# A change to a kernel

A Trainium2 kernel in raw Bass. Each change is traced through the code before it is run; then its result is given, and at the end why.

## The inputs

From the reference program:

~~~python
kernel_name = 'mk_decoder_preln_d2_seqx_r8_c05b1f'
~~~

The reference program's inputs, by name, type and shape:

~~~text
x: float32 [4, 256, 256]
ctx_512: float32 [4, 256, 64]
L0_attn_log_decay: float32 [16]
L0_attn_Wq: float32 [256, 256]
L0_attn_Wk: float32 [256, 256]
L0_attn_Wv: float32 [256, 256]
L0_attn_Wo: float32 [256, 256]
L0_attn_Wg1: float32 [256, 16]
L0_attn_Wg2: float32 [16, 256]
L0_attn_norm_w: float32 [256]
L0_xattn_W: float32 [1, 128]
L0_xattn_b: float32 [1]
L0_ffn_gate_w: float32 [16, 256]
L0_ffn_w1: float32 [16, 352, 256]
L0_ffn_w2: float32 [16, 256, 176]
L0_ffn_shared_w1: float32 [704, 256]
L0_ffn_shared_w2: float32 [256, 352]
L1_attn_wq: float32 [256, 256]
L1_attn_wk: float32 [256, 256]
L1_attn_wv: float32 [256, 256]
L1_attn_wo: float32 [256, 256]
L1_xattn_Wq: float32 [2048, 256]
L1_xattn_w_kc_q: float32 [16, 128, 192]
L1_xattn_w_kc_kv: float32 [16, 128, 64]
L1_xattn_W_qr: float32 [16, 192, 64]
L1_xattn_W_kr: float32 [16, 64, 64]
L1_xattn_Wo: float32 [256, 2048]
L1_ffn_gate_w: float32 [16, 256]
L1_ffn_w13: float32 [16, 352, 256]
L1_ffn_w2: float32 [16, 256, 176]
L1_ffn_sw13: float32 [704, 256]
L1_ffn_sw2: float32 [256, 352]
~~~

## The kernel

This version passes the check below. Parts that the changes do not touch are left out, as marked.

~~~python
from contextlib import ExitStack
import numpy as np
import concourse.bass as bass
from concourse import mybir
F32 = mybir.dt.float32
F32R = mybir.dt.float32r
BF16 = mybir.dt.bfloat16
ALU = mybir.AluOpType
ACT = mybir.ActivationFunctionType
AX = mybir.AxisListType.X
P = 128
D = 256
NB, SEQ = 4, 256
TILES = NB * SEQ // P
KD = D // P
# ... lines 16 to 26 left out
XH, XK, XQ, XR, XC = 16, 128, 192, 64, 64
GROUPS = XH // 4
# ... lines 29 to 35 left out
XP, XPACK = pack_layout()
# ... lines 37 to 53 left out
def build(nc, d, out):
    with ExitStack() as ctx:
# ... lines 56 to 61 left out
        ps = ctx.enter_context(nc.psum_tensor("ps", [P, 8, 512], F32))
# ... lines 63 to 73 left out
        def k(name):
            a, b = CONST[name]
            return cst[:, a:b]
        ident = k("ident")
# ... lines 78 to 98 left out
            og = sb("og", [P, 2, 2, SEQ], c=phase)
            on = sb("on", [P, 2, SEQ], c=phase)
# ... lines 101 to 149 left out
        with phase:
# ... lines 151 to 156 left out
            merged_o = sb("merged_o", [P, GROUPS, 2, D], c=phase)
# ... lines 158 to 166 left out
            wx = sb("wx", [P, 2, XPACK], c=phase)
            kvc = sb("kvc", [P, 2, NB, SEQ], c=phase)
        kvT = wqkv0[:, 0:2, :, :].rearrange("p a k d -> p (a k d)").rearrange("p (b s) -> p b s", b=NB)
        kv_tok = wqkv0[:, 2, :, :].rearrange("p k d -> p (k d)").rearrange("p (t c) -> p t c", t=TILES)
# ... lines 171 to 176 left out
        wq_loaded, wkv_loaded, wg_loaded, wo_loaded, w1_loaded, xb_loaded, xb_b_loaded = map(
            sem, ("wq_loaded", "wkv_loaded", "wg_loaded", "wo_loaded", "w1_loaded", "xb_loaded", "xb_b_loaded"))
        x_done, x_part = sem("x_done"), sem("x_part")
        norm_stats, norm_var, norm_ln, norm_rstd, norm_done = map(sem, ("norm_stats", "norm_var", "norm_ln", "norm_rstd", "norm_done"))
        eps_ready = sem("eps_ready")
        setup_v = sem("setup_v")
        dt_exp = sem("dt_exp")
        dt_ready = sem("dt_ready")
# ... lines 185 to 191 stand in the diff
            sem, ("pe_o", "og_ready", "sq_ready", "pe_ss", "rms_ready", "rec_ready", "on_ready", "pe_out"))
        pe_xb, pe_xa, xa_ready, xsig_ready, xsig_scaled, xb_part = map(sem, ("pe_xb", "pe_xa", "xa_ready", "xsig_ready", "xsig_scaled", "xb_part"))
        out_done = sem("out_done")
        wx_in = [sem(f"wx_in{u}") for u in range(2)]
        cx_in, kvc_in = sem("cx_in"), sem("kvc_in")
        (x_zeroed, kv_products, kv_rotated, pe_kv_tokens, kv_tokens_copied, pe_merged_q, merged_q_copied, pe_merged_s, merged_s_copied, pe_merged_o, merged_o_copied, pe_latent, rope_products, latent_rotated, pe_operand, operand_hi, pe_xscores, xmax_done,
         probs_scaled, pe_probs_t, probs_t_by_vector, probs_t_by_scalar, operand_lo, kv_hi, kv_lo, xprobs_done, pe_contexts, sums_inverted, contexts_copied, pe_xout) = map(sem, (
# ... lines 199 to 219 left out
        HALVES = 2 * NB
        STEPS = 3 * HALVES
        def step_scores(n):
            return ps[:, 4 + 2 * (n % 2):6 + 2 * (n % 2), :]
        def by_group(tile, b, half, m):
# ... lines 225 to 231 stand in the diff
        XB_BANK = (1, 3)
        XA_BANK = 7
# ... lines 234 to 242 left out
        UNITS = NB * GROUPS
        TILE_ORDER = (1, 0, 2)
        def xscore_bank(ab):
            return 3 + ab
# ... lines 247 to 252 stand in the diff
            return FIRST_ORDER[u] if isinstance(i, int) and i == 0 else (u // 2, u % 2)
        def next_split(i, last, u):
# ... lines 255 to 269 left out
        def _(sp):
# ... lines 271 to 289 left out
            for l in range(2):
# ... lines 291 to 304 left out
                if l == 0:
                    sp.wait_ge(x_done, 8 * 3)
                    for hg in range(2):
                        sp.dma_start(wx[:, hg, :], d["wx"][hg, :, :]).then_inc(wx_in[hg], 16)
                    sp.dma_start(kvc[:, :, :, :], d["kvc"]).then_inc(kvc_in, 16)
                    sp.wait_ge(x_done, 8 * 4)
                    kv_tables = CX["coskv"][0]
                    sp.dma_start(cx[:, 0:kv_tables], d["cx"][:, 0:kv_tables]).then_inc(cx_in, 16)
                    sp.dma_start(cx[:, kv_tables:], d["cx"][:, kv_tables:]).then_inc(kvc_in, 16)
                    for hg in range(2, GROUPS):
                        sp.wait_ge(merged_o_copied, hg - 1)
                        sp.dma_start(wx[:, hg % 2, :], d["wx"][hg, :, :]).then_inc(wx_in[hg % 2], 16)
            of = out.rearrange("b n d -> (b n) d").rearrange("(t p) d -> p t d", p=P)
            for b in range(NB):
                sp.wait_ge(x_done, 8 * 5 + 2 * b + 2)
                sp.dma_start(of[:, 2 * b:2 * b + 2, :], X[:, 2 * b:2 * b + 2, :]).then_inc(out_done, 16)
            sp.wait_ge(out_done, 16 * NB)
        @block.vector
        def _(v):
            def norm(n, b):
                norm_statistics(n, b)
                normalise(n, b)
            def norm_statistics(n, b):
# ... lines 328 to 340 left out
            def normalise(n, b):
                v.wait_ge(norm_rstd, norm_seq(n, b) + 1)
                for t in (2 * b, 2 * b + 1):
                    v.tensor_scalar(xn[:, t, :], X[:, t, :], mv[:, t, 0:1], rstd[:, t:t + 1],
                                    ALU.subtract, ALU.mult).then_inc(norm_done, 1)
            def flat(x):
                return x.rearrange("p m s -> p (m s)")
            def project1(b, j):
# ... lines 349 to 357 left out
            def reciprocals(b):
                v.wait_ge(p_done, STEPS + 6 * b + 6)
                v.reciprocal(prec_q[:, :], psum_q[:, b % 2, :]).then_inc(rec_ready, 1)
            def spread_reciprocals(b):
                v.wait_ge(rec_ready, NB + b + 1)
                if b >= 1:
                    v.wait_ge(pe_ss, NB + b)
                v.tensor_copy(prec_r[:, :, :], prec_q[:, :].unsqueeze(2).to_broadcast([P, 32, HD])).then_inc(spread_ready, 1)
            def scaled(l, b):
                if b >= 1:
                    v.wait_ge(pe_out, NB * l + b)
                if l == 0:
# ... lines 370 to 372 left out
                    for m in range(2):
                        v.scalar_tensor_tensor(on[:, m, :], og[:, b % 2, m, :], normw[:, m:m + 1], rrec[:, m, :], ALU.mult, ALU.mult).then_inc(on_ready, 1)
# ... lines 375 to 381 stand in the diff
                    v.tensor_tensor(X[:, 2 * b + t, :], X[:, 2 * b + t, :], ps[:, out_bank(l, b), 256 * t:256 * t + 256], ALU.add).then_inc(
                        x_done if l else x_part, 1)
# ... lines 384 to 388 left out
            def decayed(n):
                v.wait_ge(pe_s, n + 1)
                b, half, k = n // 6, n // 3 % 2, n % 3
# ... lines 392 to 397 left out
            def row_max(n):
                v.wait_ge(pe_s, STEPS + n + 1)
                heads = 4 if n % 3 == 0 else 2
                v.tensor_reduce(nm[:, n % 2, 0:2 * heads].rearrange("p (i h) -> p i h", h=heads), step_scores(n).rearrange("p i (h s) -> p i h s", h=heads),
                                AX, ALU.max, negate=True).then_inc(max_done, 1)
            def copy_transposed(n):
                v.wait_ge(pe_ta, n + 1)
                b, half, k = n // 6, n // 3 % 2, n % 3
                if k == 0:
                    v.tensor_copy(P0[:, b % 2, 8 * half:8 * half + 4, 0:128], ps[:, 2, :].rearrange("p (h q) -> p h q", h=4)).then_inc(ta_copied, 1)
                else:
                    v.tensor_copy(by_group(P0, b, half, k - 1)[:, :, :, 128:256], ps[:, 2, :].rearrange("p (i e q) -> p i e q", i=2, e=2)).then_inc(ta_copied, 1)
            def attention0():
# ... lines 411 to 456 left out
                normalise(2, NB - 1)
            def attention1():
# ... lines 459 to 488 stand in the diff
                    v.tensor_tensor(token_half(1, kk, hf), ps[:, 2 * kk + hf, :], token_half(0, kk, hf).bitcast(F32), ALU.subtract).then_inc(xt_lo, 1)
            def weight(l, n, u, gate):
                v.wait_ge(pe_up_part[l], n + 1)
                v.tensor_tensor(weighted_h[:, u % 2, :], ps[:, 5 + u % 2, :], gate[:, u % 2, :], ALU.mult).then_inc(weighted[l], 1)
# ... lines 493 to 501 left out
            def experts(l):
# ... lines 503 to 509 left out
                for i, last in blocks(v):
                    for u in range(2 * RING):
# ... lines 512 to 514 left out
                        slot, hf = half_chunk(i, last, u)
# ... lines 516 to 589 left out
            def split_lo(l, c, slot):
                v.wait_ge(w_hi[l], c + 1)
                v.tensor_tensor(wlo[:, slot, :], raw[:, slot, :], whi[:, slot, :].bitcast(F32), ALU.subtract).then_inc(w_lo[l], 1)
            def cross():
                v.wait_ge(x_done, 8 * 4)
                def rope(w, j):
# ... lines 596 to 602 left out
                for hg in range(GROUPS):
# ... lines 604 to 608 left out
                    for part in range(2):
                        v.wait_ge(pe_merged_s, 2 * hg + part + 1)
                        for piece, j, e in ((0, 0, 0), (0, 0, 1), (1, 1, 0), (2, 1, 1), (3, 2, 0), (3, 2, 1)):
                            col = XC * ((j + e) % 2)
                            v.tensor_scalar(merged_s[:, hg, part, piece, col:col + XC], ps[:, 4 + part, 128 * j + XC * e:128 * j + XC * e + XC],
                                            gm[:, j, e:e + 1], None, ALU.mult).then_inc(merged_s_copied, 1)
                    if hg == 2:
                        v.wait_ge(kvc_in, 32)
                        for j, tab in enumerate(("coskv", "sinkv")):
                            v.tensor_tensor(kvc[:, j, :, :], kvc[:, j, :, :], kx(tab).unsqueeze(1).to_broadcast([P, NB, SEQ]), ALU.mult).then_inc(kv_products, 1)
# ... lines 619 to 625 stand in the diff
                                    ALU.subtract).then_inc(operand_lo, 1)
                def row_max(w, st):
                    v.wait_ge(pe_xscores, 2 * w + st + 1)
                    for ab in range(2):
                        v.tensor_reduce(neg_max[:, st, ab, :], ps[:, xscore_bank(ab), :].rearrange("p (e s) -> p e s", e=2),
                                        AX, ALU.max, negate=True).then_inc(xmax_done, 1)
# ... lines 632 to 639 left out
                def copy_transposed(w, lt):
                    v.wait_ge(pe_probs_t, 4 * w + 2 * lt + 2)
                    v.tensor_copy(probs_t[:, 1, lt, :], ps[:, turned_bank(1), :]).then_inc(probs_t_by_vector, 1)
                def add_output(b):
                    v.wait_ge(pe_xout, GROUPS * (b + 1))
                    for t in range(2):
                        v.tensor_tensor(X[:, 2 * b + t, :], X[:, 2 * b + t, :], ps[:, 7, 256 * t:256 * t + 256], ALU.add).then_inc(x_done, 1)
                    norm_statistics(5, b)
                v.wait_ge(kv_hi, 1)
                v.tensor_tensor(kvl[:, :, :], kvT[:, :, :], kvh[:, :, :].bitcast(F32), ALU.subtract).then_inc(kv_lo, 1)
                for w in range(UNITS):
                    more = w + 1 < UNITS
# ... lines 652 to 681 stand in the diff
                router_probabilities(1, 0)
                act_low(1, 0, 0)
# ... lines 684 to 701 left out
        def _(a):
            def norm(n, b):
                if n == 0 and b == 0:
                    a.wait_ge(eps_ready, 2)
                a.wait_ge(norm_var, 2 * norm_seq(n, b) + 2)
                a.activation(lnvar[:, 2 * b:2 * b + 2], mv[:, 2 * b:2 * b + 2, 1], ACT.Ln, bias=epsc[:, 0:1]).then_inc(norm_ln, 1)
                a.wait_ge(norm_ln, norm_seq(n, b) + 1)
                a.activation(rstd[:, 2 * b:2 * b + 2], lnvar[:, 2 * b:2 * b + 2], ACT.Exp, scale=-0.5).then_inc(norm_rstd, 1)
# ... lines 710 to 812 left out
            def attention1():
                transposed_tokens(NB, 0)
                norm(3, 2)
                for b in range(NB):
# ... lines 817 to 821 left out
                    for st in range(2):
                        a.activation(value_columns(2 * b + st), ps[:, 6, 256 * st:256 * st + 256].rearrange("p (h e) -> p h e", h=HEADS),
# ... lines 824 to 851 stand in the diff
            def probabilities(n):
                b, half, k = n // 6, n // 3 % 2, n % 3
# ... lines 854 to 864 left out
            def copy_transposed(n):
                a.wait_ge(pe_tb, n + 1)
                b, half, k = n // 6, n // 3 % 2, n % 3
                if k == 0:
                    a.activation(P0[:, b % 2, 8 * half + 4:8 * half + 8, 0:128], ps[:, 3, :].rearrange("p (h q) -> p h q", h=4), ACT.Copy).then_inc(tb_copied, 1)
                else:
                    a.activation(by_group(P1, b, half, k - 1), ps[:, 3, :].rearrange("p (i e q) -> p i e q", i=2, e=2), ACT.Copy).then_inc(tb_copied, 1)
# ... lines 872 to 874 left out
            def tokens_high(l, hf):
                for kk in range(KD):
                    a.wait_ge(pe_ffn_xt, 4 * l + 2 * hf + kk + 1)
                    a.activation(token_half(0, kk, hf), ps[:, 2 * kk + hf, :], ACT.Copy).then_inc(xt_hi, 1)
            def copy_logits(l, hf):
                a.wait_ge(pe_logits, 2 * l + hf + 1)
                a.activation(logits_t[:, 128 * hf:128 * hf + 128], ps[:, router_bank(l, hf), 256:384], ACT.Copy).then_inc(logits_copied, 1)
            def logit_exponentials(l, hf):
                a.wait_ge(logits_shifted, 2 * l + hf + 1)
                a.activation(exp_logits[:, 4 * hf:4 * hf + 4, :], logits_s[:, 4 * hf:4 * hf + 4, :], ACT.Exp).then_inc(logits_exp, 1)
# ... lines 885 to 925 left out
            def copy_experts(l, hf):
                a.wait_ge(pe_down[l], 2 * CHUNKS - RING * (1 - hf))
                for mt in range(2):
# ... lines 929 to 941 stand in the diff
                a.activation(kvh[:, :, :], kvT[:, :, :], ACT.Copy).then_inc(kv_hi, 1)
                def exponentials(w, st):
                    if w >= 1:
                        a.wait_ge(sums_inverted, 2 * (w - 1) + st + 1)
                    for ab in range(2):
                        a.wait_ge(xmax_done, 4 * w + 2 * st + ab + 1)
# ... lines 948 to 951 left out
                def copy_transposed(w, lt):
                    a.wait_ge(pe_probs_t, 4 * w + 2 * lt + 1)
                    a.activation(probs_t[:, 0, lt, :], ps[:, turned_bank(0), :], ACT.Copy).then_inc(probs_t_by_scalar, 1)
# ... lines 955 to 957 left out
                for w in range(UNITS):
# ... lines 959 to 967 left out
                        contexts(w - 1)
                    if w % GROUPS == 1 and w > 1:
# ... lines 970 to 983 stand in the diff
                act_high(1, 0, 0)
                silu(1, 2, 2)
# ... lines 986 to 1028 left out
        def _(pe):
            def mm(o, l, r, start, stop):
                return pe.matmul(o, l, r, start=start, stop=stop, skip_group_check=True)
# ... lines 1032 to 1096 left out
            def output(l, b):
                for m in range(2):
                    pe.wait_ge(on_ready, 2 * (NB * l + b) + m + 1)
                    for t in range(2):
                        last = mm(ps[:, out_bank(l, b), 256 * t:256 * t + 256], on[:, m, 128 * t:128 * t + 128], wo[:, l, m, :], m + t == 0, m == 1)
                last.then_inc(pe_out, 1)
            def scores_by_key(n):
                b, half, k = n // 6, n // 3 % 2, n % 3
# ... lines 1105 to 1108 left out
                for h in range(heads):
                    m, e = divmod(h, 2) if k == 0 else (k - 1, h)
                    kk = (kE, kO)[e]
                    for i in range(2):
# ... lines 1113 to 1115 left out
                        else:
                            last = mm(by_head[:, i, h, :], kk[r, b, m, 0:128], qT[r, b, m, :], True, True)
                last.then_inc(pe_s, 1)
# ... lines 1119 to 1131 stand in the diff
                if n >= 2:
                    pe.wait_ge(p_done, STEPS + n - 1)
                heads = 4 if k == 0 else 2
# ... lines 1135 to 1137 left out
                for h in range(heads):
                    m, e = divmod(h, 2) if k == 0 else (k - 1, h)
                    kk = (kE, kO)[e]
# ... lines 1141 to 1160 left out
            def mixed_probabilities(b, quarter):
                st, m = divmod(quarter, 2)
                if quarter == 0:
                    pe.wait_ge(ta_copied, 6 * b + 6)
                    pe.wait_ge(tb_copied, 6 * b + 6)
                    if b >= 1:
                        pe.wait_ge(og_ready, NB + b)
# ... lines 1168 to 1170 left out
                                  (P0 if st == 0 else P1)[:, b % 2, 4 * g + 2 * m + e, :], st + m + e == 0, st + e == 2)
                if quarter == 3:
# ... lines 1173 to 1184 stand in the diff
                pe.wait_ge(xb_loaded, 16 * 2)
                links()
# ... lines 1187 to 1255 left out
            def attention1():
# ... lines 1257 to 1259 left out
                def query_or_key(b, j):
                    if b >= 2:
                        pe.wait_ge(rope_done, 6 * (b - 2) + 3 * j + 3)
                    tokens(1, rope_bank(b, j), j, b).then_inc(pe_f, 1)
                for b in range(NB):
# ... lines 1265 to 1267 left out
                    if b >= 1:
                        pe.wait_ge(v_ready, 2 * (NB + b))
                    tokens(1, 6, 2, b).then_inc(pe_v, 1)
                    if b < NB - 1:
                        for j in range(2):
                            query_or_key(b, j)
# ... lines 1274 to 1314 stand in the diff
                if (l, hf) == (1, 0):
                    pe.wait_ge(rope_products, 6 * UNITS)
# ... lines 1317 to 1323 left out
            def router_logits(l, hf):
# ... lines 1325 to 1335 left out
            def logits_by_token(l, hf):
                pe.wait_ge(logits_copied, 2 * l + hf + 1)
                pe.transpose(ps[:, router_bank(l, hf), 0:128], logits_t[:, 128 * hf:128 * hf + 128], ident).then_inc(pe_logits_tok, 1)
# ... lines 1339 to 1358 left out
            def gate_half(l, n, i, last, u):
                slot, hf = half_chunk(i, last, u)
                pe.wait_ge(w_lo[l], i * RING + slot + 1)
                if not isinstance(n, int) or n >= EARLY:
                    pe.wait_ge(silu_done[l], n)
                three(gate_bank(n), slot, 0, hf).then_inc(pe_gate_part[l], 1)
            def up_half(l, n, i, last, u):
                slot, hf = half_chunk(i, last, u)
# ... lines 1367 to 1369 left out
            def down_half(l, n, i, last, u):
                slot, hf = half_chunk(i, last, u)
# ... lines 1372 to 1406 left out
            def y_tokens(l, hf):
                pe.wait_ge(y_copied, 4 * l + 2 * hf + 2)
                for t in range(4 * hf, 4 * hf + 4):
                    for mt in range(2):
                        last = pe.transpose(ps[:, y_bank(t), 256 * (t % 2) + 128 * mt:256 * (t % 2) + 128 * mt + 128],
# ... lines 1412 to 1421 stand in the diff
                    if n >= 2:
                        pe.wait_ge(rope_products, 2 * (n - 2) + 2)
                    for part in range(2):
                        for kk in range(KD):
# ... lines 1426 to 1458 stand in the diff
                    for kk in range(KD):
                        for t in range(2):
                            last = pe.transpose(ps[:, 7, 256 * kk + 128 * t:256 * kk + 128 * t + 128], xn[:, 2 * b + t, 128 * kk:128 * kk + 128], ident)
                    last.then_inc(pe_xt, 1)
                    if hg == 1:
                        pe.wait_ge(xt_ready, 8 + 1)
                        pe.wait_ge(merged_q_copied, 8)
# ... lines 1466 to 1477 stand in the diff
                    if w >= 1:
                        pe.wait_ge(operand_lo, w)
                    group = w % GROUPS
                    for part in range(2):
                        for pair in range(2):
                            half = slice(64 * (1 - pair), 64 * (1 - pair) + 64)
                            mm(ps[half, 2, 256 * pair:256 * pair + 256], merged_s[:, group, part, 1 + pair, half], latent_rot[:, 1, part, :], part == 0, False)
                    for pair in range(2):
                        pe.wait_ge(latent_rotated, 6 * w + 4 + 2 * pair)
                        for part in range(2):
                            last = mm(ps[:, 2, 256 * pair:256 * pair + 256], merged_s[:, group, part, 3 * pair, :], latent_rot[:, 2 * pair, part, :], False, part == 1)
                    last.then_inc(pe_operand, 1)
# ... lines 1490 to 1495 stand in the diff
                    if 2 * w + st >= 1:
                        pe.wait_ge(xprobs_done, 2 * w + st)
                    for pair in range(2):
                        for i, (t, kv) in enumerate(((tSh, kvh), (tSh, kvl), (tSl, kvh))):
                            for ab in range(2):
                                rows = slice(64 * ab, 64 * ab + 64)
                                last = mm(ps[:, xscore_bank(ab), 256 * pair:256 * pair + 256], t[rows, pair, 128 * st:128 * st + 128], kv[rows, b, :], i == 0, i == 2)
                    last.then_inc(pe_xscores, 1)
# ... lines 1504 to 1509 stand in the diff
                        elif ab == 0:
                            pe.wait_ge(probs_t_by_scalar, 2 * w + 1)
                        elif 2 * w + lt >= 1:
                            pe.wait_ge(probs_t_by_vector, 2 * w + lt)
                        for pair in range(2):
                            for st in range(2):
                                last = pe.transpose(ps[:, turned_bank(ab), 256 * pair + 128 * st:256 * pair + 128 * st + 128],
                                                    probs_q[:, w % 2, st, ab, pair, 128 * lt:128 * lt + 128], ident)
                        last.then_inc(pe_probs_t, 1)
# ... lines 1519 to 1526 stand in the diff
                    last.then_inc(pe_contexts, 1)
                def output(w):
# ... lines 1529 to 1535 stand in the diff
                        for pair in range(2):
                            last = mm(ps[:, 7, 256 * t:256 * t + 256], contexts_sb[:, pair, 128 * t:128 * t + 128], merged_o[:, hg, pair, :],
                                      hg + t + pair == 0, hg == 3 and pair == 1)
# ... lines 1539 to 1547 stand in the diff
                    if more:
# ... lines 1549 to 1570 stand in the diff
                gate_half(1, 2, 0, False, 2)
                up_half(1, 1, 0, False, 1)
# ... lines 1573 to 1663 left out
    turn = np.arange(XC) ^ (XC // 2)
    wq, wk, wv = (i[f"L1_attn_w{c}"] for c in "qkv")
# ... lines 1666 to 1701 left out
~~~

## The check

Each version is built for the chip and then run in the instruction-level simulator with its race detector on. The run must end, and the outputs must be finite and agree with the reference within bounds. A version can fail by a data race, a semaphore race, a deadlock, NaN or inf, wrong values, a read of memory that it has not written, or a refusal by the build. The simulator fills memory that was never written with NaN and refuses most reads of bytes that still belong to an earlier tile.

## Change 1, to the kernel above

~~~diff
--- before.py
+++ after.py
@@ -185,7 +185,7 @@
         pe_xt, xt_ready, pe_q, pe_k, pe_v, pe_g1, pe_gate, pe_f = map(sem, ("pe_xt", "xt_ready", "pe_q", "pe_k", "pe_v", "pe_g1", "pe_gate", "pe_f"))
         g1_ready, gate_ready, q_ready, k_ready, v_ready = map(sem, ("g1_ready", "gate_ready", "q_ready", "k_ready", "v_ready"))
         spread_ready = sem("spread_ready")
-        rope_done, q_sum, k_sum, pe_turn = map(sem, ("rope_done", "q_sum", "k_sum", "pe_turn"))
+        rope_done, q_sum, k_sum, pe_turn, k_turned = map(sem, ("rope_done", "q_sum", "k_sum", "pe_turn", "k_turned"))
         pe_s, p_done, max_done, pe_ta, ta_copied, pe_tb, tb_copied = map(
             sem, ("pe_s", "p_done", "max_done", "pe_ta", "ta_copied", "pe_tb", "tb_copied"))
         pe_o, og_ready, sq_ready, pe_ss, rms_ready, rec_ready, on_ready, pe_out = map(
@@ -225,7 +225,10 @@
             return tile[:, b % 2, 8 * half:8 * half + 8, :].rearrange("p (i m e) q -> p i m e q", i=2, m=2)[:, :, m]
         def value_bank(l, b):
             return 0 if l else 1
-        RECIPROCAL_BANK = 1
+        def reciprocal_bank(b):
+            return 2 if b == NB - 1 else 1
+        def turn_bank(b):
+            return 0 if b >= 2 else 2
         def rope_bank(b, j):
             return 4 * ((b + 1) % 2) + j
         PIECE_BANK = dict(x=2, q=0, k=2, v=0, g1=2, gate=0)
@@ -247,6 +250,7 @@
         def turned_bank(ab):
             return 5 + ab
         CONTEXT_BANK = 5
+        KV_TOKEN_BANK = 3
         def half_chunk(i, last, u):
             if last:
                 return u % RING, u // RING
@@ -375,7 +379,7 @@
                 else:
                     v.wait_ge(pe_ss, NB + b + 1)
                     v.wait_ge(og_ready, NB + b + 1)
-                    v.tensor_tensor(flat(on[:, :, :]), flat(og[:, b % 2]), ps[:, RECIPROCAL_BANK, :], ALU.mult).then_inc(on_ready, 2)
+                    v.tensor_tensor(flat(on[:, :, :]), flat(og[:, b % 2]), ps[:, reciprocal_bank(b), :], ALU.mult).then_inc(on_ready, 2)
             def add_out(l, b):
                 v.wait_ge(pe_out, NB * l + b + 1)
                 for t in range(2):
@@ -459,30 +463,45 @@
                 for b in range(NB - 1):
                     for j in range(2):
                         project1(b, j)
-                for turn in range(HALVES + 4):
-                    for k in range(3):
-                        n = 3 * turn + k
-                        if n < STEPS:
-                            row_max(n)
-                        if n < 2:
-                            project1(NB - 1, n)
-                        if 2 <= n < STEPS + 2:
-                            copy_transposed(n - 2)
-                        b = turn // 2 - 1
-                        if (turn % 2, k) == (0, 0) and 0 <= b < NB:
-                            reciprocals(b)
-                            spread_reciprocals(b)
-                        if (turn % 2, k) == (0, 1) and 1 <= b <= NB:
+                for n in range(STEPS):
+                    turn, k = divmod(n, 3)
+                    b = turn // 2 - 1
+                    row_max(n)
+                    if n < 2:
+                        project1(NB - 1, n)
+                    if n >= 2:
+                        copy_transposed(n - 2)
+                    if n == 5:
+                        turned_keys(NB - 2)
+                    if n == 7:
+                        turned_keys(NB - 1)
+                    if b >= 0 and (turn % 2, k) == (0, 0):
+                        reciprocals(b)
+                    if b >= 0 and (turn % 2, k) == (0, 2):
+                        if b >= 1:
                             scaled(1, b - 1)
-                        if (turn % 2, k) == (1, 0) and 1 <= b <= NB:
-                            add_out(1, b - 1)
-                            norm_statistics(4, b - 1)
-                        if (turn, k) == (HALVES, 2):
-                            normalise(4, 0)
-                            normalise(4, 1)
-                        if (turn, k) == (HALVES + 1, 1):
-                            normalise(4, 2)
+                        spread_reciprocals(b)
+                    if b >= 1 and (turn % 2, k) == (1, 1):
+                        add_out(1, b - 1)
+                        norm_statistics(4, b - 1)
+                copy_transposed(STEPS - 2)
+                copy_transposed(STEPS - 1)
+                reciprocals(NB - 1)
+                scaled(1, NB - 2)
+                spread_reciprocals(NB - 1)
+                normalise(4, 0)
+                normalise(4, 1)
+                add_out(1, NB - 2)
+                scaled(1, NB - 1)
+                norm_statistics(4, NB - 2)
+                normalise(4, NB - 2)
+                add_out(1, NB - 1)
+                norm_statistics(4, NB - 1)
                 normalise(4, NB - 1)
+            def turned_keys(b):
+                v.wait_ge(pe_turn, 2 * b + 2)
+                for half, sign in ((kE, "even_s"), (kO, "odd_s")):
+                    v.tensor_scalar(half[:, b].rearrange("p m s -> p (m s)"), ps[:, turn_bank(b) + 1, :], k(sign), None, ALU.mult).then_inc(k_turned, 1)
             def tokens_low(l, hf):
                 for kk in range(KD):
                     v.wait_ge(xt_hi, 4 * l + 2 * hf + kk + 1)
@@ -619,7 +638,7 @@
                         v.wait_ge(kv_products, 2)
                         v.tensor_tensor(kvT[:, :, :], kvc[:, 0, :, :], kvc[:, 1, :, :], ALU.add).then_inc(kv_rotated, 1)
                 v.wait_ge(pe_kv_tokens, 1)
-                v.tensor_copy(kv_tok[:, :, :], ps[:, 7, :].rearrange("p (t c) -> p t c", t=TILES)).then_inc(kv_tokens_copied, 1)
+                v.tensor_copy(kv_tok[:, :, :], ps[:, KV_TOKEN_BANK, :].rearrange("p (t c) -> p t c", t=TILES)).then_inc(kv_tokens_copied, 1)
                 def operand_rest(w):
                     v.wait_ge(operand_hi, w + 1)
                     v.tensor_tensor(tSl[:, :, :].rearrange("p e s -> p (e s)"), ps[:, 2, :], tSh[:, :, :].rearrange("p e s -> p (e s)").bitcast(F32),
@@ -652,30 +671,34 @@
                     operand_rest(w)
                     if more:
                         rope(w + 1, 0)
+                    else:
+                        split_lo(1, 0, 0)
                     row_max(w, 0)
                     if w >= 1:
                         copy_transposed(w - 1, 0)
                     if more:
                         rope(w + 1, 1)
+                    else:
+                        split_lo(1, 1, 1)
                     if w >= 1:
                         copy_transposed(w - 1, 1)
+                    if w == 0:
+                        rope(1, 2)
                     row_max(w, 1)
                     normalise_probs(w, 0)
-                    if more:
+                    if more and w >= 1:
                         rope(w + 1, 2)
                     normalise_probs(w, 1)
                     if w % GROUPS == 1 and w > 1:
                         add_output(w // GROUPS - 1)
                     if w % GROUPS == 2 and w > 2:
                         normalise(5, w // GROUPS - 1)
+                tokens_low(1, 0)
                 copy_transposed(UNITS - 1, 0)
-                split_lo(1, 0, 0)
                 copy_transposed(UNITS - 1, 1)
-                tokens_low(1, 0)
-                split_lo(1, 1, 1)
                 split_lo(1, 2, 2)
+                router_maxima(1, 0)
                 add_output(NB - 1)
-                router_maxima(1, 0)
                 normalise(5, NB - 1)
                 weight_shared(1, 0)
                 tokens_low(1, 1)
@@ -824,28 +847,34 @@
                                      ACT.Copy).then_inc(v_ready, 1)
                     if 1 <= b < NB - 1:
                         turned(b - 1)
-                for turn in range(HALVES + 4):
-                    for k in range(3):
-                        n = 3 * turn + k
-                        if 2 <= n < STEPS + 2:
-                            copy_transposed(n - 2)
-                        if n < STEPS:
-                            probabilities(n)
-                        if n in (1, 3):
-                            turned(NB - 2 + n // 2)
-                        b = turn // 2 - 2
-                        if (turn % 2, k) == (0, 0) and 0 <= b < NB:
-                            a.wait_ge(pe_o, NB + b + 1)
-                            a.activation(og[:, b % 2].rearrange("p m s -> p (m s)"), ps[:, value_bank(1, b), :], ACT.Copy).then_inc(og_ready, 1)
-                        if (turn, k) == (HALVES, 1):
-                            norm(4, 0)
-                            norm(4, 1)
-                        if (turn, k) == (HALVES + 1, 1):
-                            norm(4, 2)
+                for n in range(STEPS):
+                    turn, k = divmod(n, 3)
+                    b = turn // 2 - 1
+                    if n >= 2:
+                        copy_transposed(n - 2)
+                    if b >= 1 and (turn % 2, k) == (0, 1):
+                        copy_mixed(b - 1)
+                    probabilities(n)
+                    if n == 5:
+                        turned_queries(NB - 2)
+                    if n == 7:
+                        turned_queries(NB - 1)
+                copy_transposed(STEPS - 2)
+                copy_transposed(STEPS - 1)
+                copy_mixed(NB - 2)
+                norm(4, 0)
+                norm(4, 1)
+                copy_mixed(NB - 1)
+                norm(4, NB - 2)
                 norm(4, NB - 1)
+            def copy_mixed(b):
+                a.wait_ge(pe_o, NB + b + 1)
+                a.activation(og[:, b % 2].rearrange("p m s -> p (m s)"), ps[:, value_bank(1, b), :], ACT.Copy).then_inc(og_ready, 1)
+            def turned_queries(b):
+                a.wait_ge(pe_turn, 2 * b + 1)
+                a.activation(qT[:, b].rearrange("p m s -> p (m s)"), ps[:, turn_bank(b), :], ACT.Copy).then_inc(q_ready, 1)
             def turned(b):
-                a.wait_ge(pe_turn, 2 * b + 1)
-                a.activation(qT[:, b].rearrange("p m s -> p (m s)"), ps[:, 2, :], ACT.Copy).then_inc(q_ready, 1)
+                turned_queries(b)
                 a.wait_ge(pe_turn, 2 * b + 2)
                 for half, sign in ((kE, "even_s"), (kO, "odd_s")):
                     a.activation(half[:, b].rearrange("p m s -> p (m s)"), ps[:, 3, :], ACT.Identity, scale=k(sign)).then_inc(k_ready, 1)
@@ -929,13 +958,18 @@
                     a.activation(y_sb[:, mt, hf, :], ps[:, 2 * mt + hf, :], ACT.Copy).then_inc(y_copied, 1)
             def cross():
                 a.wait_ge(x_done, 8 * 4)
+                def copy_merged_outputs(hg):
+                    a.wait_ge(pe_merged_o, hg + 1)
+                    a.activation(merged_o[:, hg, :, :].rearrange("p e n -> p (e n)"), ps[:, 6, :], ACT.Copy).then_inc(merged_o_copied, 1)
                 for hg in range(GROUPS):
+                    if hg % 2 == 0:
+                        copy_merged_outputs(hg)
                     for jj in range(4):
                         a.wait_ge(pe_merged_q, 4 * hg + jj + 1)
                         a.activation(merged_q[:, hg, :, :, LO * jj:LO * jj + LO], ps[:, jj, 0:2 * XQ].rearrange("p (k h f) -> p k h f", k=KD, h=2),
                                      ACT.Copy).then_inc(merged_q_copied, 1)
-                    a.wait_ge(pe_merged_o, hg + 1)
-                    a.activation(merged_o[:, hg, :, :].rearrange("p e n -> p (e n)"), ps[:, 6, :], ACT.Copy).then_inc(merged_o_copied, 1)
+                    if hg % 2:
+                        copy_merged_outputs(hg)
                     a.wait_ge(pe_xt, 8 + hg + 1)
                     a.activation(xT4[:, :, hg, :], ps[:, 7, :].rearrange("p (k s) -> p k s", k=KD), ACT.Copy).then_inc(xt_ready, 1)
                 a.wait_ge(kv_rotated, 1)
@@ -970,14 +1004,14 @@
                         norm(5, w // GROUPS - 1)
                     if w >= UNITS - EARLY:
                         split_hi(1, w - UNITS + EARLY, w - UNITS + EARLY, 0)
+                tokens_high(1, 0)
                 spread_rows(1)
                 copy_transposed(UNITS - 1, 0)
+                copy_logits(1, 0)
                 copy_transposed(UNITS - 1, 1)
-                tokens_high(1, 0)
                 contexts(UNITS - 1)
-                copy_logits(1, 0)
+                logit_exponentials(1, 0)
                 norm(5, NB - 1)
-                logit_exponentials(1, 0)
                 silu(1, 0, 0)
                 tokens_high(1, 1)
                 silu(1, 1, 1)
@@ -1119,13 +1153,17 @@
             def turned(b):
                 for j, summed in enumerate((q_sum, k_sum)):
                     pe.wait_ge(summed, b + 1)
-                    if b >= 1 and j == 0:
+                    if b in (1, 3) and j == 0:
                         pe.wait_ge(q_ready, NB + b)
-                    if b >= 1 and j == 1:
+                    if b == 1 and j == 1:
                         pe.wait_ge(k_ready, 2 * (NB + b))
+                    if b == 2 and j == 0:
+                        pe.wait_ge(rope_done, 6 * NB)
+                    if b == 3 and j == 1:
+                        pe.wait_ge(k_turned, 2)
                     for m in range(2):
                         for t in range(2):
-                            last = pe.transpose(ps[:, 2 + j, 256 * m + 128 * t:256 * m + 128 * t + 128], sg[:, b % 2, 2 * j, 256 * t + 128 * m:256 * t + 128 * m + 128], ident)
+                            last = pe.transpose(ps[:, turn_bank(b) + j, 256 * m + 128 * t:256 * m + 128 * t + 128], sg[:, b % 2, 2 * j, 256 * t + 128 * m:256 * t + 128 * m + 128], ident)
                     last.then_inc(pe_turn, 1)
             def scores_by_query(n):
                 b, half, k = n // 6, n // 3 % 2, n % 3
@@ -1173,12 +1211,12 @@
                     last.then_inc(pe_o, 1)
             def reciprocals_by_feature(b):
                 pe.wait_ge(spread_ready, b + 1)
-                if b >= 1:
+                if 1 <= b < NB - 1:
                     pe.wait_ge(x_done, 8 * 3 + 2 * b)
                 for m in range(2):
                     for qt in range(2):
                         at = 16 * qt + 8 * m
-                        last = pe.transpose(ps[:, RECIPROCAL_BANK, 256 * m + 128 * qt:256 * m + 128 * qt + 128],
+                        last = pe.transpose(ps[:, reciprocal_bank(b), 256 * m + 128 * qt:256 * m + 128 * qt + 128],
                                             prec_r[:, at:at + 8, :].rearrange("p h c -> p (h c)"), ident)
                 last.then_inc(pe_ss, 1)
             def attention0():
@@ -1274,41 +1312,54 @@
                     if 1 <= b < NB - 1:
                         turned(b - 1)
                 pe.wait_ge(setup_v, 2)
-                for turn in range(HALVES + 4):
-                    for k in range(3):
-                        n = 3 * turn + k
-                        if n < STEPS:
-                            if n % 6 == 0:
-                                pe.wait_ge(q_ready, NB + turn // 2 + 1)
-                                pe.wait_ge(k_ready, 2 * (NB + turn // 2) + 2)
-                            if n == 0:
-                                pe.wait_ge(x_done, 8 * 3)
-                                pe.wait_ge(rope_done, 6 * (NB - 1))
-                            if n == 1:
-                                pe.wait_ge(v_ready, 4 * NB)
-                            scores_by_query(n)
-                        if n < 2:
-                            query_or_key(NB - 1, n)
-                        if n == 1:
-                            turned(NB - 2)
-                        if 2 <= n < STEPS + 2:
-                            if n in (2, 4):
-                                pe.wait_ge(q_ready, 2 * NB - 2 + n // 2)
-                                pe.wait_ge(k_ready, 4 * NB - 4 + n)
-                            transposed_probabilities(n - 2)
-                        if n == 3:
-                            pe.wait_ge(ta_copied, 2)
-                            pe.wait_ge(tb_copied, 2)
-                            turned(NB - 1)
-                        b = turn // 2 - 1
-                        if (turn % 2, k) == (0, 2) and 0 <= b < NB:
-                            mixed_probabilities(b, 0)
-                        if turn % 2 and 0 <= b < NB:
-                            mixed_probabilities(b, k + 1)
-                        if (turn % 2, k) == (1, 2) and 0 <= b < NB:
-                            reciprocals_by_feature(b)
-                        if (turn % 2, k) == (0, 2) and 1 <= b <= NB:
+                for n in range(STEPS):
+                    turn, k = divmod(n, 3)
+                    b = turn // 2 - 1
+                    if n % 6 == 0:
+                        pe.wait_ge(q_ready, NB + b + 2)
+                        if b < 1:
+                            pe.wait_ge(k_ready, 2 * (NB + b + 2))
+                        else:
+                            pe.wait_ge(k_turned, 2 * b)
+                    if n == 0:
+                        pe.wait_ge(x_done, 8 * 3)
+                        pe.wait_ge(rope_done, 6 * (NB - 1))
+                    if n == 1:
+                        pe.wait_ge(v_ready, 4 * NB)
+                    scores_by_query(n)
+                    if n < 2:
+                        query_or_key(NB - 1, n)
+                    if n >= 2:
+                        transposed_probabilities(n - 2)
+                    if n == 4:
+                        turned(NB - 2)
+                    if n == 7:
+                        turned(NB - 1)
+                    if b >= 1 and (turn % 2, k) == (0, 1):
+                        mixed_probabilities(b - 1, 3)
+                        reciprocals_by_feature(b - 1)
+                    if b >= 0 and (turn % 2, k) == (0, 2):
+                        if b == 0:
+                            pe.wait_ge(q_ready, 2 * NB)
+                        mixed_probabilities(b, 0)
+                    if b >= 0 and (turn % 2, k) == (1, 0):
+                        mixed_probabilities(b, 1)
+                        if b >= 1:
                             output(1, b - 1)
+                    if b >= 0 and (turn % 2, k) == (1, 1):
+                        mixed_probabilities(b, 2)
+                transposed_probabilities(STEPS - 2)
+                transposed_probabilities(STEPS - 1)
+                mixed_probabilities(NB - 2, 3)
+                reciprocals_by_feature(NB - 2)
+                pe.wait_ge(wx_in[0], 16)
+                merged_keys(0)
+                for quarter in range(4):
+                    mixed_probabilities(NB - 1, quarter)
+                reciprocals_by_feature(NB - 1)
+                output(1, NB - 2)
+                merged_outputs(0)
+                output(1, NB - 1)
             def tokens_turned(l, hf):
                 if (l, hf) == (0, 0):
                     pe.wait_ge(gate_ready, NB)
@@ -1412,10 +1463,38 @@
                                             y_sb[:, mt, hf, 128 * (t % 4):128 * (t % 4) + 128], ident)
                     if t % 2:
                         last.then_inc(pe_y_tokens, 1)
+            def part_of(slot, name, rows=P):
+                a, b = XP[name]
+                return wx[0:rows, slot, a:b]
+            def merged_queries(hg):
+                wq = part_of(hg % 2, "wq").rearrange("p (h d) -> p h d", h=4)
+                kcq = part_of(hg % 2, "kcq").rearrange("p (h q) -> p h q", h=4)
+                for jj in range(4):
+                    if hg >= 1:
+                        pe.wait_ge(merged_q_copied, 4 * (hg - 1) + jj + 1)
+                    if hg == 2 and jj < 2:
+                        pe.wait_ge(rope_products, 6 - 2 * jj)
+                    for kk in range(KD):
+                        last = mm(ps[:, jj, XQ * kk:XQ * kk + XQ], wq[:, jj, 128 * kk:128 * kk + 128], kcq[:, jj, :], True, True)
+                    last.then_inc(pe_merged_q, 1)
+            def merged_keys(hg):
+                qrT = part_of(hg % 2, "qrT", XR).rearrange("p (h f) -> p h f", h=2)
+                krT = part_of(hg % 2, "krT", XR)
+                for part in range(2):
+                    if hg >= 1:
+                        pe.wait_ge(merged_s_copied, 12 * (hg - 1) + 6 * part + 6)
+                    for j in range(3):
+                        last = mm(ps[:, 4 + part, 128 * j:128 * j + 128], qrT[:, part, 128 * j:128 * j + 128], krT[:, XC * j:XC * j + 2 * XC], True, True)
+                    last.then_inc(pe_merged_s, 1)
+            def merged_outputs(hg):
+                kckv = part_of(hg % 2, "kckv").rearrange("p (h c) -> p h c", h=4)
+                woT = part_of(hg % 2, "woT").rearrange("p (h n) -> p h n", h=4)
+                if hg >= 1:
+                    pe.wait_ge(merged_o_copied, hg)
+                for jj in range(4):
+                    last = mm(ps[64 * (jj % 2):64 * (jj % 2) + 64, 6, 256 * (jj // 2):256 * (jj // 2) + 256], kckv[:, jj, :], woT[:, jj, :], True, True)
+                last.then_inc(pe_merged_o, 1)
             def cross():
-                def part_of(slot, name, rows=P):
-                    a, b = XP[name]
-                    return wx[0:rows, slot, a:b]
                 pe.wait_ge(on_ready, 4 * NB)
                 def latent_queries(w, j):
                     b, hg, n, tile = w // GROUPS, w % GROUPS, 3 * w + j, TILE_ORDER[j]
@@ -1426,33 +1505,14 @@
                             last = mm(ps[:, n % 2, 256 * part:256 * part + 256], merged_q[:, hg, kk, part, 128 * tile:128 * tile + 128], xT4[:, kk, b, :], kk == 0, kk == 1)
                     last.then_inc(pe_latent, 1)
                 for hg in range(GROUPS):
-                    slot = hg % 2
-                    pe.wait_ge(wx_in[slot], 16 * (hg // 2 + 1))
-                    wq = part_of(slot, "wq").rearrange("p (h d) -> p h d", h=4)
-                    kcq = part_of(slot, "kcq").rearrange("p (h q) -> p h q", h=4)
-                    qrT = part_of(slot, "qrT", XR).rearrange("p (h f) -> p h f", h=2)
-                    krT = part_of(slot, "krT", XR)
-                    kckv = part_of(slot, "kckv").rearrange("p (h c) -> p h c", h=4)
-                    woT = part_of(slot, "woT").rearrange("p (h n) -> p h n", h=4)
-                    for jj in range(4):
-                        if hg >= 1:
-                            pe.wait_ge(merged_q_copied, 4 * (hg - 1) + jj + 1)
-                        if hg == 2 and jj < 2:
-                            pe.wait_ge(rope_products, 6 - 2 * jj)
-                        for kk in range(KD):
-                            last = mm(ps[:, jj, XQ * kk:XQ * kk + XQ], wq[:, jj, 128 * kk:128 * kk + 128], kcq[:, jj, :], True, True)
-                        last.then_inc(pe_merged_q, 1)
-                    for part in range(2):
-                        if hg >= 1:
-                            pe.wait_ge(merged_s_copied, 12 * (hg - 1) + 6 * part + 6)
-                        for j in range(3):
-                            last = mm(ps[:, 4 + part, 128 * j:128 * j + 128], qrT[:, part, 128 * j:128 * j + 128], krT[:, XC * j:XC * j + 2 * XC], True, True)
-                        last.then_inc(pe_merged_s, 1)
-                    if hg >= 1:
-                        pe.wait_ge(merged_o_copied, hg)
-                    for jj in range(4):
-                        last = mm(ps[64 * (jj % 2):64 * (jj % 2) + 64, 6, 256 * (jj // 2):256 * (jj // 2) + 256], kckv[:, jj, :], woT[:, jj, :], True, True)
-                    last.then_inc(pe_merged_o, 1)
+                    pe.wait_ge(wx_in[hg % 2], 16 * (hg // 2 + 1))
+                    if hg == 2:
+                        merged_keys(hg)
+                        merged_outputs(hg)
+                    merged_queries(hg)
+                    if hg % 2:
+                        merged_keys(hg)
+                        merged_outputs(hg)
                     b = hg
                     pe.wait_ge(*((xt_ready, 8 + b) if b else (x_done, 8 * 4)))
                     pe.wait_ge(norm_done, 8 * 4 + 2 * b + 2)
@@ -1466,12 +1526,9 @@
                         for j in range(3):
                             latent_queries(0, j)
                 pe.wait_ge(merged_q_copied, 4 * GROUPS)
-                pe.wait_ge(merged_o_copied, GROUPS)
-                pe.wait_ge(merged_s_copied, 12 * GROUPS)
-                pe.wait_ge(xt_ready, 8 + NB)
                 pe.wait_ge(kv_rotated, 1)
                 for t in range(TILES):
-                    last = pe.transpose(ps[:, 7, XC * t:XC * t + XC], kvT[0:XC, t // 2, 128 * (t % 2):128 * (t % 2) + 128], ident[0:XC, 0:XC])
+                    last = pe.transpose(ps[:, KV_TOKEN_BANK, XC * t:XC * t + XC], kvT[0:XC, t // 2, 128 * (t % 2):128 * (t % 2) + 128], ident[0:XC, 0:XC])
                 last.then_inc(pe_kv_tokens, 1)
                 def query_side(w):
                     pe.wait_ge(latent_rotated, 6 * w + 2)
@@ -1490,6 +1547,7 @@
                 def scores(w, st):
                     b = w // GROUPS
                     if w == 0 and st == 0:
+                        pe.wait_ge(kv_tokens_copied, 1)
                         pe.wait_ge(kv_lo, 1)
                     if st == 0:
                         pe.wait_ge(operand_lo, w + 1)
@@ -1504,6 +1562,8 @@
                 def transposed_probabilities(w, lt):
                     pe.wait_ge(probs_scaled, 2 * w + 2)
                     for ab in range(2):
+                        if w + lt == 0:
+                            pe.wait_ge(*((merged_o_copied, GROUPS) if ab else (merged_s_copied, 12 * GROUPS)))
                         if ab == 0 and lt == 0:
                             if w >= 1:
                                 pe.wait_ge(contexts_copied, w)
@@ -1519,8 +1579,6 @@
                 def weighted_contexts(w):
                     pe.wait_ge(probs_t_by_scalar, 2 * w + 2)
                     pe.wait_ge(probs_t_by_vector, 2 * w + 2)
-                    if w == 0:
-                        pe.wait_ge(kv_tokens_copied, 1)
                     for lt in range(2):
                         for ab in range(2):
                             last = mm(ps[64 * ab:64 * ab + 64, CONTEXT_BANK, :], kv_tok[:, 2 * (w // GROUPS) + lt, :], probs_t[:, ab, lt, :], lt == 0, lt == 1)
@@ -1529,7 +1587,7 @@
                     b, hg = w // GROUPS, w % GROUPS
                     pe.wait_ge(contexts_copied, w + 1)
                     if w == 0:
-                        pe.wait_ge(kv_tokens_copied, 1)
+                        pe.wait_ge(xt_ready, 8 + NB)
                     elif hg == 0:
                         pe.wait_ge(x_done, 8 * 4 + 2 * b)
                     for t in range(2):
@@ -1539,9 +1597,13 @@
                     last.then_inc(pe_xout, 1)
                 for w in range(UNITS):
                     more = w + 1 < UNITS
+                    if w == 1:
+                        latent_queries(2, 0)
                     query_side(w)
-                    if more:
+                    if more and w != 1:
                         latent_queries(w + 1, 0)
+                    if not more:
+                        output(w - 2)
                     scores(w, 0)
                     if w >= 1:
                         transposed_probabilities(w - 1, 0)
@@ -1549,22 +1611,24 @@
                         latent_queries(w + 1, 1)
                     if w >= 1:
                         transposed_probabilities(w - 1, 1)
+                    if w == 0:
+                        latent_queries(1, 2)
                     scores(w, 1)
-                    if more:
+                    if more and w >= 1:
                         latent_queries(w + 1, 2)
-                    if w >= 2:
+                    if w >= 2 and more:
                         output(w - 2)
                     if w >= 1:
                         weighted_contexts(w - 1)
+                tokens_turned(1, 0)
                 output(UNITS - 2)
                 transposed_probabilities(UNITS - 1, 0)
+                router_logits(1, 0)
                 transposed_probabilities(UNITS - 1, 1)
-                tokens_turned(1, 0)
+                logits_by_token(1, 0)
                 weighted_contexts(UNITS - 1)
-                router_logits(1, 0)
+                gate_half(1, 0, 0, False, 0)
                 output(UNITS - 1)
-                gate_half(1, 0, 0, False, 0)
-                logits_by_token(1, 0)
                 up_half(1, 0, 0, False, 0)
                 gate_half(1, 1, 0, False, 1)
                 tokens_turned(1, 1)
~~~

### Trace

1. The hunks, in order.
 - A new semaphore `k_turned`.
 - `RECIPROCAL_BANK` (1) becomes `reciprocal_bank(b)`, bank 2 for b=3. `turn_bank(b)` is 2 for b<2 and 0 for b>=2. `KV_TOKEN_BANK = 3` replaces bank 7.
 - Vector: `scaled` uses the new bank, the attention1 loop is rewritten, and `turned_keys` is added (reads turn_bank+1, writes kE/kO, increments k_turned).
 - Vector cross: kv copy from bank 3, `rope(1, 2)` moved in w=0, split_lo and tokens_low moved.
 - Scalar: attention1 loop rewritten, `copy_mixed`, `turned_queries`, merged_o copy order by parity, cross tail reordered.
 - PE: waits in `turned`, `reciprocals_by_feature` and the attention1 loop. `merged_keys(0)` and `merged_outputs(0)` move into the attention1 tail. Cross order changes, with kv transposes on bank 3 and some waits moved.

2. Bank use in attention1. Scores use 4..7 (`step_scores`), transposed probabilities 2 and 3, value bank 0 (layer 1), reciprocals 1 (2 for b=3), `rope_bank(b, j)` = 4*((b+1)%2)+j. For b=3 that is 0 and 1; for b=2 it is 4 and 5. So `query_or_key(3, j)` at n=0,1 writes banks 0 and 1, and project1(3, j) on Vector reads them, ending in rope_done up to 6*NB=24.

3. Does `turned(2)` at PE n=4 overwrite banks 0/1 while project1(3) reads them? `if b == 2 and j == 0: pe.wait_ge(rope_done, 6 * NB)` covers both. The body of project1 is left out, but query_or_key's `6 * (b - 2) + 3 * j + 3` fits three increments per (b, j), so 24 is the whole. Vector issues project1(3,0) and (3,1) after row_max(0) and row_max(1), which need scores 0 and 1 only. No cycle here.

4. `turned(3)` at PE n=7, j=0 rewrites bank 0: `if b in (1, 3) and j == 0: pe.wait_ge(q_ready, NB + b)` is q_ready>=7. The count is 4 from layer 0, then b=0, 1, 2, so 7 means turned_queries(2) is done. For j=1, `pe.wait_ge(k_turned, 2)` means both reads of bank 1 for b=2. Scalar issues turned_queries(2) at n=5, Vector turned_keys(2) at n=5. Their pe_turn thresholds are 2b+1=5 and 2b+2=6; turned(0), (1), (2) give 2 each, total 6, and b=3 gives 7 and 8. The counts meet.

5. Where are turned(0) and turned(1)? The b loop runs `turned(b - 1)` at b=1 and b=2, on banks 2/3 with Scalar copying. For b=1, q_ready>=5 and k_ready>=10 hold back banks 2/3. The first transposed probabilities write bank 2 at n=2 (2-2=0). What orders that after Scalar's reads of turned(1)? The old code had explicit waits at n=2 (q_ready >= 7, k_ready >= 14) and those belong to turned(2). Now PE at n=0 waits `q_ready, NB + b + 2` with b=-1: 5, and k_ready 2*5=10. That covers turned(0) only. Turned(1) gives q_ready 6 and k_ready 12, waited at n=6, later than n=2.

6. Is there another link? transposed_probabilities(0) has to wait for p_done, which Scalar's `probabilities(0)` increments. On Scalar, `turned(1)` is issued in the b loop at b=2, before probabilities(0). ScalarE is strict FIFO, and PE waits on a completion of a later Scalar instruction. The race detector's reading of same-engine completion is the doubt. The transposed step's wait lines are left out, though `scores_by_query` uses `p_done, STEPS + n - 1`, so p_done counts steps. The old n==2 wait was q_ready >= 7, which counted turned(2), whose reads came after probabilities(1) on Scalar. The old code for turned(2) at n=1 wrote banks 2/3 after q_ready>=6, k_ready>=12. In the new code p_done for n=0 is a completion later in Scalar's in-order queue than the reads of banks 2/3. Scalar's probabilities(0) waits on max_done and follows the turned(1) instructions, and its later completion implies theirs in a FIFO engine.

7. Values for b=3: `if n == 1: pe.wait_ge(v_ready, 4 * NB)`, bank 6, kept; layer 0 gives 8 and layer 1 gives 8. Scores(1) at banks 6/7 are safe. Scores(0) in 4/5 wait `rope_done 18`, which is project1 for b=0..2.

8. Bank 0 and `mixed_probabilities(0, 0)`, at n=8 (b=0, k=2 of even turn 2). It waits `q_ready, 2 * NB` = 8, so turned_queries(3) has read bank 0. Scalar does that at n=7, and turned(3) on PE is at n=7. mixed(0,0) waits ta_copied/tb_copied 6; Vector at n=8 does copy_transposed(6) while copy(5) is done at n=7. Before turned_keys(3) at Vector n=7, PE has issued turned(3), whose k_turned>=2 comes from Vector n=5. Fine. Bank 1: reciprocals_by_feature(0) writes it at n=13 (turn 4, k=1, b=1). It waits spread_ready 1, incremented after Vector's n=8 spread_reciprocals(0), which follows turned_keys(3) at n=7 on Vector. So it is after the last read of bank 1.

9. n%6==0 key waits: n=6, b=0 (`b = 2//2-1`): q_ready>=6, k_ready>=12. n=12, b=1: q_ready 7, k_turned 2. n=18, b=2: 8, 4. Matches sequence 2 and 3 keys. kE/kO for b=2 are written by Vector only now. k_ready totals 12 afterwards; is a k_ready above 12 waited elsewhere? The printed lines show none.

10. Deadlock test for the middle. At n=13 PE does scores(13), transposed(11), then mixed(0,3), reciprocals(0). Scalar at n=13: copy_transposed(11), copy_mixed(0) waiting pe_o 5, then probabilities(13). PE transposed(11) needs p 11, ready. Vector at n=13: row_max, copy(11). At n=14 Vector: row_max(14), copy(12), `scaled(1, 0)` waiting pe_ss 5 and og_ready 5, both from n=13, then spread_reciprocals(1) waiting pe_ss 5. PE n=14: scores(14) needs p_done 13 steps, transposed(12), mixed(1,0) waits og_ready>=5. Good. PE n=15: mixed(1,1), output(1,0) waiting on_ready 10. Vector n=16: add_out(0). PE n=19: mixed(1,3), reciprocals(1) waits x_done 24+2, produced at Vector n=16. Good. on has a single buffer: scaled(b>=1) waits pe_out. At n=20 scaled(1,1) waits pe_out 5, output at 15.
 Out bank of output(1,b) is not printed; the x_done wait protecting the reciprocal bank 1 shows it is bank 1 for b=0 and 1. For b=0, output follows scaled's read through on_ready.

11. Tail. Vector: copy(22), copy(23), reciprocals(3), scaled(1,2) (pe_ss 7, og_ready 7), spread(3), normalise(4,0/1), add_out(2), scaled(1,3), norm_statistics, normalise(4,2), add_out(3). PE: transposed(22), (23), mixed(2,3), reciprocals(2) (x_done 24+4=28, from add_out(1) at Vector n=22), merged_keys(0), mixed(3,0..3), reciprocals(3) into bank 2, output(1,2), merged_outputs(0), output(1,3).
 reciprocals(3) in bank 2 needs copy_transposed of bank 2 finished: mixed(3) waits ta_copied 24, good. scaled(1,3) waits pe_out>=7, output(1,2) after reciprocals(3) on PE; spread(3) precedes. norm order: Scalar copy_mixed(2), norm(4,0), norm(4,1), copy_mixed(3), norm(4,2), norm(4,3). Vector normalise(4,0) and normalise(4,1) wait norm_rstd from stats(4,0) at n=16 and stats(4,1) at n=22. normalise(4,2) needs Scalar's norm(4,2) after copy_mixed(3), which PE feeds without it. No cycle.
 output(1,3) into bank 1 (if one bank) after add_out(2)? The left-out `out_bank(l, b)` takes b, so may alternate. If it were the same, on_ready for b=3 comes from scaled(1,3), issued after add_out(2) on Vector. Either way ordered.

12. merged_keys(0) writes banks 4 and 5 after `wx_in[0] >= 16`. Readers there: probabilities(22) in 4/5 and row_max; step 23 uses 6/7. PE's transposed(22), (23) wait p_done, and p_done follows the max. Safe. merged_outputs(0) writes bank 6, scores of step 23, also done. The wx DMA is issued on x_done 24, and merged_s, merged_o are written only after x_done 32. No cycle: PE waits only wx_in.

13. Does merged_s overlay a live tile? Vector cross starts after `x_done, 8 * 4`, the same gate as before; the allocations are unchanged. Scalar's `copy_merged_outputs(0)` first also follows its x_done wait.

14. Cross setup on PE: hg=0: merged_queries(0) in banks 0..3, after `on_ready, 4 * NB`. That counts 16: layer 0 gives 8 and layer 1 2 per b. Reached means scaled(1,3), so bank 2's reciprocals and bank 0's og reads (og_ready 8) are past. Banks 1/3: out bank for b=3 is read by add_out(3), which may come after on_ready. Is merged_queries(0) jj=1 (bank 1) now ordered after add_out(1,3)? Previously the loop body was the same: only `on_ready` before it. If out_bank(1, 3) were bank 1, the old code would race too, and it passes; the same wait order holds, so out_bank must differ there or... the x_done wait for reciprocals concerns b-1. Now what of merged_outputs(0) and merged_keys(0), newly earlier, against out_bank(1, b)? For output(1,2) and output(1,3) the bank could be 4..7 when b is late.

15. Correction to that doubt: old `reciprocals_by_feature(b)` waited x_done 24+2b for b>=1 including 3, so add_out(b-1) was ordered before rewriting bank 1 through either reason. The new code drops it for b=3 and moves to bank 2, implying output(1,2) shares bank 1 with reciprocals. The bank of output(1,3) is left out. In the old PE order merged keys on 4/5 and outputs on 6 also followed output(1,3) with no x_done wait until xT4's bank 7: `(x_done, 8 * 4)` before writing bank 7. That guard fits out_bank(1,3)=7, outside 4, 5 and 6. With bank 7, output(1,3) after step 23's scores is past p_done. Consistent.

16. Cross order: PE hg=0: wx wait, queries(0), transposes, xt. hg=1: queries(1), keys(1), outputs(1). hg=2: keys(2), outputs(2), queries(2). hg=3: queries(3), keys(3), outputs(3). Scalar: merged_o(0), q(0), xt0; q(1), o(1), xt1; o(2), q(2), xt2; q(3), o(3), xt3. The orders match. `merged_o_copied, hg - 1` on SP frees the wx slot: for hg=2 it waits merged_o_copied>=1, meaning outputs(0) copied. Formerly outputs(0) came after queries(0) and keys(0), so its copy meant all reads of slot 0 were over. Now outputs(0) runs before queries(0), which reads `wq` and `kcq` from wx slot 0. Is SP's DMA of wx[2] into slot 0 ordered after queries(0)? SP waits merged_o_copied >= 1, and Scalar performs that copy first after x_done 32, before q(0). PE's queries(0) may be still reading.

17. Any other SP wait at that place? Printed: `sp.wait_ge(x_done, 8 * 4)`, two cx DMAs, then `sp.wait_ge(merged_o_copied, hg - 1)`, then `sp.dma_start(wx[:, hg % 2, :] ...`. Nothing links to pe_merged_q. PE's queries(0) wait on on_ready only, and nothing in merged_o_copied depends on PE after output(1,3). Via x_done 32: add_out(3) needs output(1,3), which precedes queries(0). So no edge. For hg=3 the wait is merged_o_copied>=2, outputs(1) after queries(1): ordered.

18. Real timing: x_done 32 comes an add after on_ready plus output; queries(0) need eight matmuls of 192 columns without waits for hg=0. They probably read before the DMA lands, but nothing orders it; a race detector flags unordered read and write. The same scan applies to hg=2's successor: none, no wx[4].

19. Remaining places, briefly. kv transposes in bank 3 wait merged_q_copied 16; scores(0,0) writes bank 3 after kv_tokens_copied. transposed_probabilities banks 5/6 get the moved waits. rope(1,2) and latent_queries(1,2) use bank n%2 with rope_products `2 * (n - 2) + 2`; order 3,4,5 on both sides in w=0, and w=1 issues latent (2,0) before query_side(1): fine. output(0) waits xt_ready for bank 7.

20. Weighing: the certain finding is the wx slot 0 overwrite against merged_queries(0), a write by DMA with no order against PE reads. No deadlock precedes it. The riskiest other link, Scalar's FIFO in step 6, is weaker. The forecast is a data race on `wx`, met when the third load is issued.

Verdict before the run: it fails with a data race (chance of passing: 12 in 100).

### Result

The version failed with a data race.

~~~text
RaceCondition: Single-core race (core 0)
WRITE(wx) without proper synchronization with prior op READ(wx) which is PE instruction #1978, but this WRITE is only synchronized with PE instructions through #1976. The current op is SDMA packets on HWDGE queue of SP (qSPDynamicHW) engines 0,1,2,3,4,5,6,7,8,9,10,11,12,13,14,15 (#47 on engine 0).
Prior Instruction I-5837 :  PE Matmult out=[dt.float32@ps_set+192:[[4096, 128], [1, 192]]] in=[dt.float32@wx_set+1024:[[8192, 128], [1, 192]], dt.float32@wx_set+128:[[8192, 128], [1, 128]]] start_tensor_calc=True stop_tensor_calc=True tile_size=(128, 128) tile_position=(0, 0)  update:S[pe_merged_q]++1
Current Instruction I-140 :  SP DMACopy wait:S[merged_o_copied]>=1 out=[dt.float32@wx_set:[[8192, 128], [1, 4096]]] in=[dt.float32@in_wx_set+1048576:[[4096, 128], [1, 4096]]] queue=qSPDynamicHW mode=Copy oob_is_err=True cce_op=AluOpType.bypass single_packet=False ant_dge_precooked=True  update:S[wx_in0]+=16
~~~

## Trying a fix

Steps 16 and 17 found this fault. WRITE(wx) is the SP load of `wx` block 2 into slot 0, cleared only by `merged_o_copied` >= 1, so through PE #1976. READ(wx), PE #1978, is a matmul of `merged_queries(0)`. SP must also wait for that group's queries; slot 1 is already ordered.

~~~diff
--- before.py
+++ after.py
@@ -318,4 +318,5 @@
                     for hg in range(2, GROUPS):
                         sp.wait_ge(merged_o_copied, hg - 1)
+                        sp.wait_ge(pe_merged_q, 4 * (hg - 1))
                         sp.dma_start(wx[:, hg % 2, :], d["wx"][hg, :, :]).then_inc(wx_in[hg % 2], 16)
             of = out.rearrange("b n d -> (b n) d").rearrange("(t p) d -> p t d", p=P)
~~~

`pe_merged_q` reaches 4 when the last query matmul of group 0 completes and 8 for group 1; the kept wait covers keys and outputs. Later increments follow the counted ones on PE. Neither group needs the load it now holds back, so no cycle arises. The main risk is a second fault hidden further on, in the reordered cross phase, such as a moved bank wait or the early `rope(1, 2)`. Chance of passing: 80 in 100.

The patched version passed the check.

The run confirms the repair, though not on a chip. It cures the fault: the reload of slot 0 waits for its query reads. "cleared only by `merged_o_copied` >= 1" is false: `sp.wait_ge(x_done, 8 * 4)` also stands before the load, and #1976 is likely the end of `output(1, NB - 1)`, reached through it and also through Scalar's copy, which follows the same `x_done` wait. The wait for 8 at hg=3 adds nothing needed, since `merged_outputs(1)` follows those queries. No part of the change is given up.

## Why change 1 failed

A buffer that another engine reads may be refilled only after waits that together imply every read of it; the rule comes from the code and the message. Before the change, the matmuls that end in `pe_merged_o` came last among the reads of each slot. Matmuls complete in order, as the Trainium skill's TensorE page states, so their copy implied the query reads. In the change, `merged_outputs(0)` comes before `merged_queries(0)`, so the copy of its result no longer implies that group's query reads of slot 0. A chip has the same unordered DMA write; whether bytes clash there depends on timing.

The trace in hindsight. The forecast before the run was right. Steps 16 and 17 decided it.

Step 17's "queries(0) wait on on_ready only" is false: `pe.wait_ge(wx_in[hg % 2], 16 * (hg // 2 + 1))` also stands there, value 16 at hg=0. Step 14's "only `on_ready` before it" has the same slip. Neither wait orders the reload, so the finding holds.

Steps 10, 14 and 15 inferred output banks from the left-out `out_bank`. Steps 3 and 6 leaned on left-out lines of `project1` and `transposed_probabilities`. The patched version keeps those parts and passes, which settles these doubts for the check, though it does not prove each inferred bank. The trace named no second fault, and the run showed none.

To carry over. When reads of a refilled buffer are reordered, recheck every refill wait that relied on one reader being last: the waits before the refill, taken together, must still imply all the earlier reads of that slot by other engines.
